# A change to a kernel

A Trainium2 kernel in raw Bass. Each change is traced through the code before it is run; then its result is given, and at the end why.

## The inputs

From the reference program:

~~~python
kernel_name = 'mk_dlrm_tower_d1_rec_r8_9929d6'
~~~

The reference program's inputs, by name, type and shape:

~~~text
dense_ctx: float32 [1024, 16]
ids: int32 [1024, 32]
tbl_0: float32 [12500, 32]
tbl_1: float32 [1250, 32]
tbl_2: float32 [125000, 32]
tbl_3: float32 [12500, 32]
tbl_4: float32 [12500, 32]
tbl_5: float32 [12500, 32]
tbl_6: float32 [1000, 32]
tbl_7: float32 [125000, 32]
tbl_8: float32 [125000, 32]
tbl_9: float32 [12500, 32]
tbl_10: float32 [1000, 32]
tbl_11: float32 [1000, 32]
tbl_12: float32 [1000, 32]
tbl_13: float32 [1000, 32]
tbl_14: float32 [1000, 32]
tbl_15: float32 [1250, 32]
tbl_16: float32 [125000, 32]
tbl_17: float32 [1250, 32]
tbl_18: float32 [1000, 32]
tbl_19: float32 [125000, 32]
tbl_20: float32 [125000, 32]
tbl_21: float32 [125000, 32]
tbl_22: float32 [1000, 32]
tbl_23: float32 [1250, 32]
tbl_24: float32 [1250, 32]
tbl_25: float32 [12500, 32]
tbl_26: float32 [1250, 32]
tbl_27: float32 [1250, 32]
tbl_28: float32 [1000, 32]
tbl_29: float32 [1000, 32]
tbl_30: float32 [1000, 32]
tbl_31: float32 [1250, 32]
W_top1: float32 [145, 512]
b_top1: float32 [512]
W_top2: float32 [512, 256]
b_top2: float32 [256]
W_top3: float32 [256, 1]
L0_rec_W0: float32 [128, 1024]
L0_rec_b0: float32 [128]
L0_rec_W1: float32 [128, 2048]
L0_rec_b1: float32 [128]
L0_rec_W2: float32 [1, 2048]
L0_rec_b2: float32 [1]
~~~

## The kernel

This version passes the check below.

~~~python
from contextlib import ExitStack
import concourse.bass as bass
from concourse import mybir
F32 = mybir.dt.float32
F32R = mybir.dt.float32r
I32 = mybir.dt.int32
ALU = mybir.AluOpType
ACT = mybir.ActivationFunctionType
AX_X = mybir.AxisListType.X
P = 128
BANK = 512
BATCH, FIELDS, DIM = 1024, 32, 32
HID = 64
CHUNK = 1024
ROWS = CHUNK // DIM
CHUNKS = BATCH * DIM // CHUNK
QUADS = P // FIELDS
PART = CHUNK // QUADS
GATHERS = PART // DIM
ROLLS = 4
H_ROLL = 16
UNROLL = 4
PAIR = 2
PAIRS0 = ROLLS // PAIR
PAIRS1 = ROLLS
RING = 3
SPLIT_RING = 2
PLAIN_U, PLAIN_B = (1,), 3
DENSE = 16
TOP1, TOP2 = 512, 256
M1, M2 = TOP1 // P, TOP2 // P
def x_shift(quad, b):
    return ROLLS * quad + b
def first0(c):
    return (c - 1) * (PAIRS0 + PAIRS1) + PAIRS0 if not isinstance(c, int) or c > 0 else 0
def first1(c):
    return c * (PAIRS0 + PAIRS1) + PAIRS0 + (0 if is_last(c) else PAIRS0)
def slot0(c):
    return first0(c) % RING if isinstance(c, int) else first0(1) % RING
def slot1(c):
    return first1(c) % RING if isinstance(c, int) else first1(1) % RING
def is_plain(u, b):
    return u in PLAIN_U and b == PLAIN_B
def splits_before(group, u, b):
    in_group = [not is_plain(v, k) for v in range(UNROLL) for k in range(PAIRS1)]
    return group * sum(in_group) + sum(in_group[:u * PAIRS1 + b])
def is_last(c):
    return isinstance(c, int) and c == CHUNKS - 1
def not_first(c, n=1):
    return not isinstance(c, int) or c >= n
assert (PAIRS0 + PAIRS1) % RING == 0 and PAIRS1 % SPLIT_RING == 0
def build_tower(nc, gather_ids, row_base, table, w0, w0_swapped, w1_whole, w1_split, w2, b0, b1, b2,
                dense_t, wt1a, wt1b, bt1, wt2, bt2, wt3, out):
    with ExitStack() as ctx:
        def sb(name, shape, dt=F32):
            return ctx.enter_context(nc.sbuf_tensor(name, shape, dt))
        def psum(name, cols):
            return ctx.enter_context(nc.psum_tensor(name, [P, cols], F32))
        def sem(name):
            return ctx.enter_context(nc.semaphore(name))
        x_dram = nc.dram_tensor("x_dram", [CHUNKS, 2, FIELDS, CHUNK], F32).ap()
        w0_sb = sb("w0_sb", [P, ROLLS, P])
        w16_sb = sb("w16_sb", [P, QUADS, P], F32R)
        w1_plain = sb("w1_plain", [P, PAIR, P])
        w1_sb = sb("w1_sb", [P, PAIRS1 * PAIR, P])
        w1_hi = sb("w1_hi", [P, PAIRS1 * PAIR, P], F32R)
        w1_lo = sb("w1_lo", [P, PAIRS1 * PAIR, P], F32R)
        w2_sb = sb("w2_sb", [P, QUADS, HID])
        b0_sb = sb("b0_sb", [P, 1])
        b1_sb = sb("b1_sb", [P, 1])
        b2_sb = sb("b2_sb", [P, 1])
        half_ones = sb("half_ones", [P, FIELDS])
        wt1a_sb = sb("wt1a_sb", [P, TOP1])
        wt1b_sb = sb("wt1b_sb", [P, TOP1])
        wt2_sb = sb("wt2_sb", [P, M1, TOP2])
        wt3_sb = sb("wt3_sb", [P, M2])
        bt1_sb = sb("bt1_sb", [P, M1])
        bt2_sb = sb("bt2_sb", [P, M2])
        ids_sb = sb("ids_sb", [P, CHUNKS * GATHERS], I32)
        base_sb = sb("base_sb", [P, UNROLL * GATHERS], I32)
        rows_sb = sb("rows_sb", [P, UNROLL * GATHERS], I32)
        table_warm = sb("table_warm", [P, 1])
        gathered = sb("gathered", [P, UNROLL, PART])
        x_part = sb("x_part", [P, 2, PART])
        x_part16 = sb("x_part16", [P, 2, PART])
        x_base = sb("x_base", [P, 2, CHUNK])
        x_roll = sb("x_roll", [P, 2, ROLLS, CHUNK])
        h_roll = sb("h_roll", [P, 2, ROLLS, CHUNK])
        raw16 = sb("raw16", [P, PART])
        hi16 = sb("hi16", [P, PART], F32R)
        lo16 = sb("lo16", [P, PART], F32R)
        prod = sb("prod", [P, RING, PAIR, CHUNK])
        raw = sb("raw", [P, PAIR, CHUNK])
        prod_hi = sb("prod_hi", [P, SPLIT_RING, PAIR, CHUNK], F32R)
        prod_lo = sb("prod_lo", [P, SPLIT_RING, PAIR, CHUNK], F32R)
        direct = sb("direct", [P, 2, CHUNK])
        h2 = sb("h2", [P, 2, BANK])
        h2v = sb("h2v", [P, UNROLL, BANK])
        z2_sb = sb("z2_sb", [P, BANK])
        z2_sum = sb("z2_sum", [P, CHUNKS // UNROLL * (BANK // DIM)])
        top_a = sb("top_a", [P, BATCH])
        top_b = sb("top_b", [P, BATCH])
        w0_swap = h2v[:, 0, :].rearrange("p (t n) -> p t n", n=P)
        w16_raw = h2v[:, 1, :].rearrange("p (t n) -> p t n", n=P)
        w1_raw = h2v[:, 2:4, :].rearrange("p a (t n) -> p (a t) n", n=P)
        w16_swap = z2_sb[:, :].rearrange("p (t n) -> p t n", n=P)
        w16_rest = h2[:, 0, :].rearrange("p (t n) -> p t n", n=P)
        mlp1 = h_roll[:, 0, :, :]
        mlp2 = x_roll[:, 0, 0:M2, :]
        y_sb = direct[0:1, 0, :]
        z0_ps = psum("z0_ps", CHUNK)
        z1_ps = psum("z1_ps", CHUNK)
        v_ps = psum("v_ps", BANK)
        z2_ps = psum("z2_ps", BANK)
        mlp_ps = psum("mlp_ps", 2 * BANK)
        mlp_banks = [t[:, k * BANK:(k + 1) * BANK] for t in (z0_ps, z1_ps, mlp_ps) for k in range(2)]
        ids_loaded = sem("ids_loaded")
        rows_made = sem("rows_made")
        gather_done = [sem(f"gather_done{u}") for u in range(UNROLL)]
        x_stored = [sem(f"x_stored{s}") for s in range(2)]
        x_base_loaded = [sem(f"x_base_loaded{s}") for s in range(2)]
        x_part_loaded = [sem(f"x_part_loaded{s}") for s in range(2)]
        x_roll_loaded = [[sem(f"x_roll_loaded{s}_{b}") for b in range(ROLLS)] for s in range(2)]
        w0_loaded = sem("w0_loaded")
        w1_loaded = sem("w1_loaded")
        biases_loaded = sem("biases_loaded")
        mlp_loaded = sem("mlp_loaded")
        w16_loaded = sem("w16_loaded")
        w0_ready = sem("w0_ready")
        w16_summed = sem("w16_summed")
        w16_hi_ready = sem("w16_hi_ready")
        w16_rest_ready = sem("w16_rest_ready")
        w16_rest_placed = sem("w16_rest_placed")
        w16_ready = sem("w16_ready")
        w1_hi_ready = sem("w1_hi_ready")
        w1_ready = sem("w1_ready")
        ones_zeroed = sem("ones_zeroed")
        ones_ready = sem("ones_ready")
        top_b_zeroed = sem("top_b_zeroed")
        raw16_ready = sem("raw16_ready")
        hi16_ready = sem("hi16_ready")
        lo16_ready = sem("lo16_ready")
        prod_ready = sem("prod_ready")
        prod_used = sem("prod_used")
        raw_ready = sem("raw_ready")
        hi_ready = sem("hi_ready")
        lo_ready = sem("lo_ready")
        split_used = sem("split_used")
        v_done = sem("v_done")
        z2_done = sem("z2_done")
        h1_ready = sem("h1_ready")
        h1_rolled = [[sem(f"h1_rolled{s}_{a}") for a in range(1, ROLLS)] for s in range(2)]
        direct0_ready = sem("direct0_ready")
        direct1_ready = sem("direct1_ready")
        h2_ready = sem("h2_ready")
        h2v_ready = sem("h2v_ready")
        direct_summed = sem("direct_summed")
        z2_relu = sem("z2_relu")
        z2_summed = sem("z2_summed")
        z2_row = sem("z2_row")
        mlp_done = sem("mlp_done")
        mlp_relu = sem("mlp_relu")
        y_ready = sem("y_ready")
        y_stored = sem("y_stored")
        def wait(eng, s, value):
            if not isinstance(value, int) or value > 0:
                eng.wait_ge(s, value)
        def settled(eng, value):
            return value if isinstance(value, int) else eng.snap(eng.to_reg(value))
        def over_chunks(eng, step):
            groups = CHUNKS // UNROLL
            for u in range(UNROLL):
                step(u, u, 0)
            with eng.Fori(1, groups - 1) as group:
                for u in range(UNROLL):
                    step(group * UNROLL + u, u, group)
            for u in range(UNROLL):
                step((groups - 1) * UNROLL + u, u, groups - 1)
        def rows_of_z2(eng, half):
            eng.wait_ge(z2_summed, CHUNKS // UNROLL)
            row = top_b[0:1, :].rearrange("p (g u h r) -> p u h g r", u=UNROLL, h=2, r=BANK // DIM)
            for u in range(UNROLL):
                p = FIELDS * u + half
                eng.dma_start(row[:, u, half, :, :], z2_sum[p:p + 1, :].rearrange("p (g r) -> p g r", r=BANK // DIM)
                              ).then_inc(z2_row, 16)
        block = ctx.enter_context(nc.Block())
        @block.gpsimd
        def _(pool):
            nc.gpsimd.memset(half_ones[:, :], 0.0).then_inc(ones_zeroed, 1)
            pool.wait_ge(ones_zeroed, 1)
            nc.gpsimd.memset(half_ones[0:HID, 0:1], 1.0).then_inc(ones_ready, 1)
            nc.gpsimd.memset(half_ones[HID:P, 1:2], 1.0).then_inc(ones_ready, 1)
            pool.wait_ge(ids_loaded, 32)
            pool.wait_ge(ones_ready, 2)
            def gather_group(group):
                cols = UNROLL * GATHERS
                made = settled(pool, group + 1)
                for u in range(UNROLL):
                    wait(pool, gather_done[u], 16 * GATHERS * group)
                    if not isinstance(group, int):
                        pool.wait_ge(x_stored[u % 2], 16 * (group * UNROLL + u - UNROLL - u % 2 + 2))
                nc.gpsimd.tensor_tensor(rows_sb[:, :], ids_sb[:, bass.ds(group * cols, cols)], base_sb[:, :],
                                        ALU.add).then_inc(rows_made, 1)
                pool.wait_ge(ids_loaded, 32)
                pool.wait_ge(rows_made, made)
                for u in range(UNROLL):
                    for g in range(GATHERS):
                        col = u * GATHERS + g
                        nc.gpsimd.indirect_dma_start(
                            gathered[:, u, g * DIM:(g + 1) * DIM], None, table,
                            bass.IndirectOffsetOnAxis(ap=rows_sb[:, col:col + 1], axis=0),
                        ).then_inc(gather_done[u], 16)
            gather_group(0)
            with pool.Fori(1, CHUNKS // UNROLL) as group:
                gather_group(group)
        @block.sync
        def _(sp):
            def store_x(c, u):
                at = c * (2 * FIELDS * CHUNK)
                sp.wait_ge(gather_done[u], 16 * GATHERS * ((c - u) // UNROLL + 1) if isinstance(c, int)
                           else (c - u) * (16 * GATHERS // UNROLL) + 16 * GATHERS)
                for copy in range(2):
                    to = bass.AP(x_dram.tensor, at + copy * (FIELDS * CHUNK),
                                 [[PART, QUADS], [CHUNK, FIELDS], [1, PART]])
                    sp.dma_start(to, gathered[:, u, :]).then_inc(x_stored[u % 2], 16)
            def load_x(c, u):
                s = u % 2
                at = c * (2 * FIELDS * CHUNK)
                reuses = not_first(c, 2)
                stored = settled(sp, 16 * (c - s + 2))
                if reuses:
                    before = settled(sp, c - 1)
                    products0_before = settled(sp, first0(c - 2) + PAIRS0)
                    products1_before = [settled(sp, first1(c - 2) + b + 1) for b in range(ROLLS)]
                sp.wait_ge(x_stored[s], stored)
                if reuses:
                    sp.wait_ge(v_done, before)
                    sp.wait_ge(raw16_ready, before)
                    sp.wait_ge(prod_ready, products0_before)
                sp.dma_start(x_base[:, s, :], bass.AP(x_dram.tensor, at, [[0, QUADS], [CHUNK, FIELDS], [1, CHUNK]])
                             ).then_inc(x_base_loaded[s], 16)
                for b in range(ROLLS):
                    if reuses:
                        sp.wait_ge(prod_ready, products1_before[b])
                    src = bass.AP(x_dram.tensor, at + x_shift(0, b) * CHUNK,
                                  [[x_shift(1, 0) * CHUNK, QUADS], [CHUNK, FIELDS], [1, CHUNK]])
                    sp.dma_start(x_roll[:, s, b, :], src).then_inc(x_roll_loaded[s][b], 16)
                    if b == PAIR - 1:
                        sp.dma_start(x_part[:, s, :], bass.AP(x_dram.tensor, at,
                                                              [[PART, QUADS], [CHUNK, FIELDS], [1, PART]])
                                     ).then_inc(x_part_loaded[s], 16)
                        sp.dma_start(x_part16[:, s, :], bass.AP(x_dram.tensor, at + FIELDS // 2 * CHUNK,
                                                                [[PART, QUADS], [CHUNK, FIELDS], [1, PART]])
                                     ).then_inc(x_part_loaded[s], 16)
            def step(c, u, group):
                store_x(c, u)
                load_x(c, u)
            sp.dma_start(ids_sb[:, :], gather_ids).then_inc(ids_loaded, 16)
            over_chunks(sp, step)
            sp.wait_ge(top_b_zeroed, 1)
            rows_of_z2(sp, 1)
        @block.vector
        def _(dve):
            nc.vector.memset(top_b[:, :], 0.0).then_inc(top_b_zeroed, 1)
            dve.wait_ge(w0_loaded, 32)
            nc.vector.tensor_tensor(w0_sb[:, :, :], w0_sb[:, :, :], w0_swap, ALU.add).then_inc(w0_ready, 1)
            dve.wait_ge(w16_loaded, 32)
            nc.vector.tensor_tensor(w16_raw, w16_raw, w16_swap, ALU.add).then_inc(w16_summed, 1)
            dve.wait_ge(w16_summed, 1)
            nc.vector.tensor_copy(w16_sb[:, :, :], w16_raw).then_inc(w16_hi_ready, 1)
            dve.wait_ge(w16_hi_ready, 1)
            nc.vector.tensor_tensor(w16_rest, w16_raw, w16_sb[:, :, :], ALU.subtract).then_inc(w16_rest_ready, 1)
            def twice(ap):
                return ap.unsqueeze(1).to_broadcast([P, PAIR, CHUNK])
            def whole(n, slot, in0, in1):
                wait(dve, prod_used, n - RING + 1)
                nc.vector.tensor_tensor(prod[:, slot % RING, :, :], in0, in1, ALU.mult).then_inc(prod_ready, 1)
            def products0(c, u):
                s = u % 2
                dve.wait_ge(x_part_loaded[s], (c - s + 2) * 16)
                wait(dve, lo16_ready, c)
                nc.vector.tensor_tensor(raw16[:, :], x_part[:, s, :], x_part16[:, s, :], ALU.mult
                                        ).then_inc(raw16_ready, 1)
                dve.wait_ge(x_base_loaded[s], (c - s + 2) * 8)
                for k in range(PAIRS0):
                    for b in range(k * PAIR, (k + 1) * PAIR):
                        dve.wait_ge(x_roll_loaded[s][b], (c - s + 2) * 8)
                    whole(first0(c) + k, slot0(c) + k, twice(x_base[:, s, :]), x_roll[:, s, k * PAIR:(k + 1) * PAIR, :])
                    if k == 0:
                        dve.wait_ge(hi16_ready, c + 1)
                        nc.vector.tensor_tensor(lo16[:, :], raw16[:, :], hi16[:, :], ALU.subtract
                                                ).then_inc(lo16_ready, 1)
            def split_product(c, u, group, b):
                for a in range(PAIR, ROLLS):
                    dve.wait_ge(h1_rolled[u % 2][a - 1], (c - u % 2 + 2) * 16)
                before_plain = is_plain(u, b - 1) if b else is_plain((u - 1) % UNROLL, PAIRS1 - 1)
                wait(dve, split_used if before_plain else lo_ready, c * PAIRS1 + b)
                nc.vector.tensor_tensor(raw[:, :, :], h_roll[:, u % 2, PAIR:2 * PAIR, :], twice(x_roll[:, u % 2, b, :]),
                                        ALU.mult).then_inc(lo_ready if is_plain(u, b) else raw_ready, 1)
            def split_rest(c, u, group, b):
                slot = b % SPLIT_RING
                if is_plain(u, b):
                    return
                dve.wait_ge(hi_ready, splits_before(group, u, b) + 1)
                nc.vector.tensor_tensor(prod_lo[:, slot, :, :], raw[:, :, :], prod_hi[:, slot, :, :],
                                        ALU.subtract).then_inc(lo_ready, 1)
            def layer2(c, u, group):
                dve.wait_ge(v_done, c + 1)
                dve.wait_ge(h2_ready, 2 * (c + 1))
                wait(dve, z2_done, group)
                nc.vector.tensor_tensor(h2v[:, u, :], v_ps[:, :], h2[:, u % 2, :], ALU.mult).then_inc(h2v_ready, 1)
            def sum_direct(c, u):
                dve.wait_ge(direct0_ready, c + 1)
                dve.wait_ge(direct1_ready, c + 1)
                nc.vector.tensor_reduce(top_a[:, bass.ds(c * ROWS, ROWS)],
                                        direct[:, u % 2, :].rearrange("p (r d) -> p r d", d=DIM),
                                        AX_X, ALU.add).then_inc(direct_summed, 1)
            def sum_z2(group):
                dve.wait_ge(z2_relu, group + 1)
                cols = BANK // DIM
                nc.vector.tensor_reduce(z2_sum[:, bass.ds(group * cols, cols)],
                                        z2_sb[:, :].rearrange("p (r d) -> p r d", d=DIM),
                                        AX_X, ALU.add).then_inc(z2_summed, 1)
            def step(c, u, group):
                s = u % 2
                if not is_last(c):
                    products0(c + 1, (u + 1) % UNROLL)
                dve.wait_ge(h1_ready, 2 * (c + 1))
                dve.wait_ge(h1_rolled[s][0], (c - s + 2) * 16)
                for b in range(ROLLS):
                    if not (isinstance(c, int) and c == b == 0):
                        split_product(c, u, group, b)
                    whole(first1(c) + b, slot1(c) + b, h_roll[:, s, 0:PAIR, :], twice(x_roll[:, s, b, :]))
                    if (isinstance(c, int) and c == b == 0):
                        split_product(c, u, group, b)
                    if b == 1 and not_first(c):
                        layer2(c - 1, (u - 1) % UNROLL, group if u else group - 1)
                        sum_direct(c - 1, (u - 1) % UNROLL)
                    if b == 2 and u == 1 and not_first(c, UNROLL):
                        sum_z2(group - 1)
                    split_rest(c, u, group, b)
            dve.wait_ge(w16_rest_placed, 16 * QUADS)
            nc.vector.tensor_copy(w16_sb[:, :, :], w16_raw).then_inc(w16_ready, 1)
            products0(0, 0)
            dve.wait_ge(w1_loaded, 64)
            nc.vector.tensor_copy(w1_hi[:, :, :], w1_raw).then_inc(w1_hi_ready, 1)
            dve.wait_ge(w1_hi_ready, 1)
            nc.vector.tensor_tensor(w1_lo[:, :, :], w1_raw, w1_hi[:, :, :], ALU.subtract).then_inc(w1_ready, 1)
            over_chunks(dve, step)
            layer2(CHUNKS - 1, UNROLL - 1, CHUNKS // UNROLL - 1)
            sum_direct(CHUNKS - 1, UNROLL - 1)
            sum_z2(CHUNKS // UNROLL - 1)
        @block.tensor
        def _(pe):
            def mm(*args, **kw):
                return nc.tensor.matmul(*args, **kw)
            def over_banks(ps, weights, tile, start=False, stop=False):
                for j in range(CHUNK // BANK):
                    cols = slice(j * BANK, (j + 1) * BANK)
                    last = mm(ps[:, cols], weights, tile[:, cols], start=start, stop=stop)
                return last
            def whole(ps, n, slot, weights, start=False, stop=False):
                pe.wait_ge(prod_ready, n + 1)
                over_banks(ps, weights[:, 0, :], prod[:, slot % RING, 0, :], start=start)
                return over_banks(ps, weights[:, 1, :], prod[:, slot % RING, 1, :], stop=stop).then_inc(prod_used, 1)
            def split(ps, c, u, b, stop=False):
                pe.wait_ge(lo_ready, c * PAIRS1 + b + 1)
                slot = b % SPLIT_RING
                for k in range(PAIR):
                    if is_plain(u, b):
                        last = over_banks(ps, w1_plain[:, k, :], raw[:, k, :],
                                          stop=stop and k == PAIR - 1)
                        continue
                    t = b * PAIR + k
                    over_banks(ps, w1_hi[:, t, :], prod_hi[:, slot, k, :])
                    over_banks(ps, w1_hi[:, t, :], prod_lo[:, slot, k, :])
                    last = over_banks(ps, w1_lo[:, t, :], prod_hi[:, slot, k, :], stop=stop and k == PAIR - 1)
                return last.then_inc(split_used, 1)
            def layer0(c, u):
                wait(pe, h1_ready, 2 * c)
                wait(pe, direct0_ready, c)
                whole(z0_ps, first0(c), slot0(c), w0_sb[:, 0:PAIR, :], start=True)
                pe.wait_ge(lo16_ready, c + 1)
                for q in range(QUADS):
                    for part in (hi16, lo16):
                        mm(z0_ps[:, q * PART:(q + 1) * PART], w16_sb[:, q, :], part[:, :], start=False, stop=False)
                for k in range(1, PAIRS0):
                    whole(z0_ps, first0(c) + k, slot0(c) + k, w0_sb[:, k * PAIR:(k + 1) * PAIR, :],
                          stop=k == PAIRS0 - 1)
            def layer2_v(c, u):
                wait(pe, h2v_ready, c)
                for q in range(QUADS):
                    half, at = divmod(q * PART, BANK)
                    last = mm(v_ps[half * HID:(half + 1) * HID, at:at + PART], w2_sb[:, q, :],
                              x_part[:, u % 2, :], start=True, stop=True)
                last.then_inc(v_done, 1)
            def layer2_sum(h2v_count, z2_relu_count):
                pe.wait_ge(h2v_ready, h2v_count)
                wait(pe, z2_relu, z2_relu_count)
                for u in range(UNROLL):
                    last = mm(z2_ps[FIELDS * u:FIELDS * (u + 1), :], half_ones[:, :], h2v[:, u, :],
                              start=True, stop=True)
                last.then_inc(z2_done, 1)
            def step(c, u, group):
                if not is_last(c):
                    layer0(c + 1, (u + 1) % UNROLL)
                wait(pe, h2_ready, 2 * c)
                wait(pe, direct1_ready, c)
                for b in range(ROLLS):
                    whole(z1_ps, first1(c) + b, slot1(c) + b, w1_sb[:, b * PAIR:(b + 1) * PAIR, :], start=b == 0)
                    split(z1_ps, c, u, b, stop=b == ROLLS - 1)
                    if b == 1:
                        layer2_v(c, u)
                    if b == 2 and u == 0 and not_first(c):
                        layer2_sum(c, group - 1)
            pe.wait_ge(w0_ready, 1)
            pe.wait_ge(w16_ready, 1)
            layer0(0, 0)
            pe.wait_ge(w1_ready, 1)
            pe.wait_ge(ones_ready, 2)
            over_chunks(pe, step)
            layer2_sum(CHUNKS, CHUNKS // UNROLL - 1)
            halves = BATCH // BANK
            banks = len(mlp_banks)
            def free_bank(n):
                wait(pe, mlp_relu, n - banks + 1)
                return mlp_banks[n % banks]
            def top1_a(n):
                j, m = divmod(n, M1)
                mm(free_bank(n), wt1a_sb[:, m * P:(m + 1) * P], top_a[:, j * BANK:(j + 1) * BANK],
                   start=True, stop=False)
            def top1_b(n):
                j, m = divmod(n, M1)
                mm(mlp_banks[n % banks], wt1b_sb[:, m * P:(m + 1) * P], top_b[:, j * BANK:(j + 1) * BANK],
                   start=False, stop=True).then_inc(mlp_done, 1)
            pe.wait_ge(mlp_loaded, 16 * 7)
            pe.wait_ge(direct_summed, CHUNKS)
            pe.wait_ge(h2_ready, 2 * CHUNKS)
            for n in range(banks):
                top1_a(n)
            pe.wait_ge(z2_row, 16 * 2 * UNROLL)
            for n in range(halves * M1):
                if n >= banks:
                    top1_a(n)
                top1_b(n)
            n = halves * M1
            for j in range(halves):
                pe.wait_ge(mlp_relu, (j + 1) * M1)
                for m in range(M2):
                    to = free_bank(n)
                    for k in range(M1):
                        last = mm(to, wt2_sb[:, k, m * P:(m + 1) * P],
                                  mlp1[:, k, j * BANK:(j + 1) * BANK], start=k == 0, stop=k == M1 - 1)
                    last.then_inc(mlp_done, 1)
                    n += 1
            for j in range(halves):
                pe.wait_ge(mlp_relu, halves * M1 + (j + 1) * M2)
                to = free_bank(n)
                for k in range(M2):
                    last = mm(to[0:1, :], wt3_sb[:, k:k + 1],
                              mlp2[:, k, j * BANK:(j + 1) * BANK], start=k == 0, stop=k == M2 - 1)
                last.then_inc(mlp_done, 1)
                n += 1
        @block.scalar
        def _(act):
            act.dma_start(base_sb[:, :], row_base).then_inc(ids_loaded, 16)
            act.dma_start(b0_sb[:, :], b0).then_inc(biases_loaded, 16)
            act.dma_start(w0_sb[:, :, :], w0[:, 0:ROLLS, :]).then_inc(w0_loaded, 16)
            act.dma_start(w0_swap, w0_swapped[:, 0:ROLLS, :]).then_inc(w0_loaded, 16)
            act.dma_start(w16_raw, w0[:, ROLLS:, :]).then_inc(w16_loaded, 16)
            act.dma_start(w16_swap, w0_swapped[:, ROLLS:, :]).then_inc(w16_loaded, 16)
            act.dma_start(b1_sb[:, :], b1).then_inc(biases_loaded, 16)
            act.dma_start(b2_sb[:, :], b2).then_inc(biases_loaded, 16)
            act.dma_start(w1_raw, w1_split).then_inc(w1_loaded, 16)
            act.dma_start(w1_sb[:, :, :], w1_whole).then_inc(w1_loaded, 16)
            act.dma_start(w1_plain[:, :, :], w1_split[:, PLAIN_B * PAIR:(PLAIN_B + 1) * PAIR, :]).then_inc(w1_loaded, 16)
            act.dma_start(w2_sb[:, :, :], w2).then_inc(w1_loaded, 16)
            act.dma_start(wt1a_sb[:, :], wt1a).then_inc(mlp_loaded, 16)
            act.dma_start(wt1b_sb[:, :], wt1b).then_inc(mlp_loaded, 16)
            act.dma_start(wt2_sb[:, :, :], wt2).then_inc(mlp_loaded, 16)
            act.dma_start(wt3_sb[:, :], wt3).then_inc(mlp_loaded, 16)
            act.dma_start(bt1_sb[:, :], bt1).then_inc(mlp_loaded, 16)
            act.dma_start(bt2_sb[:, :], bt2).then_inc(mlp_loaded, 16)
            act.wait_ge(top_b_zeroed, 1)
            act.dma_start(top_b[1:1 + DENSE, :], dense_t).then_inc(mlp_loaded, 16)
            def relu0(c, u):
                s = u % 2
                act.wait_ge(prod_used, first0(c) + PAIRS0)
                if not_first(c, 2):
                    act.wait_ge(prod_ready, first1(c - 2) + PAIRS1)
                for half in range(2):
                    nc.scalar.activation(h_roll[half * HID:(half + 1) * HID, s, 0, :], z0_ps[0:HID, :], ACT.Relu,
                                         bias=b0_sb[0:HID, :]).then_inc(h1_ready, 1)
                wait(act, direct_summed, c - 1)
                nc.scalar.activation(direct[0:HID, s, :], z0_ps[HID:P, :], ACT.Relu,
                                     bias=b0_sb[HID:P, :]).then_inc(direct0_ready, 1)
                act.wait_ge(h1_ready, 2 * (c + 1))
                for a in range(1, ROLLS):
                    r = H_ROLL * a
                    act.dma_start(h_roll[0:P - r, s, a, :], h_roll[r:P, s, 0, :]).then_inc(h1_rolled[s][a - 1], 16)
                    act.dma_start(h_roll[P - r:P, s, a, :], h_roll[0:r, s, 0, :]).then_inc(h1_rolled[s][a - 1], 16)
            def relu1(c, u):
                s = u % 2
                act.wait_ge(split_used, (c + 1) * PAIRS1)
                wait(act, h2v_ready, c - 1)
                for half in range(2):
                    nc.scalar.activation(h2[half * HID:(half + 1) * HID, s, :],
                                         z1_ps[0:HID, half * BANK:(half + 1) * BANK], ACT.Relu,
                                         bias=b1_sb[0:HID, :]).then_inc(h2_ready, 1)
                nc.scalar.activation(direct[HID:P, s, :], z1_ps[HID:P, :], ACT.Relu,
                                     bias=b1_sb[HID:P, :]).then_inc(direct1_ready, 1)
            def relu2(done, summed):
                act.wait_ge(z2_done, done)
                wait(act, z2_summed, summed)
                nc.scalar.activation(z2_sb[:, :], z2_ps[:, :], ACT.Relu, bias=b2_sb[:, :]).then_inc(z2_relu, 1)
            def round_products(c, u, group, b):
                if is_plain(u, b):
                    return
                act.wait_ge(raw_ready, splits_before(group, u, b) + 1)
                wait(act, split_used, c * PAIRS1 + b + 1 - SPLIT_RING)
                nc.scalar.copy(prod_hi[:, b % SPLIT_RING, :, :], raw[:, :, :]).then_inc(hi_ready, 1)
            def round_pairs16(c):
                act.wait_ge(raw16_ready, c + 1)
                if not_first(c):
                    act.wait_ge(prod_used, first0(c - 1) + PAIRS0)
                nc.scalar.copy(hi16[:, :], raw16[:, :]).then_inc(hi16_ready, 1)
            def step(c, u, group):
                if not is_last(c):
                    round_pairs16(c + 1)
                round_products(c, u, group, 0)
                if not_first(c):
                    relu1(c - 1, (u - 1) % UNROLL)
                round_products(c, u, group, 1)
                if not is_last(c):
                    relu0(c + 1, (u + 1) % UNROLL)
                round_products(c, u, group, 2)
                round_products(c, u, group, 3)
                if u == 0 and not_first(c):
                    relu2(group, group - 1)
            act.wait_ge(biases_loaded, 48)
            nc.scalar.activation(table_warm[:, :], b0_sb[:, :], ACT.Relu)
            act.wait_ge(w16_rest_ready, 1)
            for q in range(QUADS):
                rows = slice(q * FIELDS + FIELDS // 2, (q + 1) * FIELDS)
                act.dma_start(w16_raw[rows, q, :], w16_rest[rows, q, :]).then_inc(w16_rest_placed, 16)
            round_pairs16(0)
            relu0(0, 0)
            over_chunks(act, step)
            relu1(CHUNKS - 1, UNROLL - 1)
            relu2(CHUNKS // UNROLL, CHUNKS // UNROLL - 1)
            rows_of_z2(act, 0)
            act.wait_ge(mlp_loaded, 16 * 7)
            act.wait_ge(prod_ready, first1(CHUNKS - 1) + PAIRS1)
            n = 0
            halves = BATCH // BANK
            for j in range(halves):
                for m in range(M1):
                    act.wait_ge(mlp_done, n + 1)
                    nc.scalar.activation(mlp1[:, m, j * BANK:(j + 1) * BANK],
                                         mlp_banks[n % len(mlp_banks)], ACT.Relu,
                                         bias=bt1_sb[:, m:m + 1]).then_inc(mlp_relu, 1)
                    n += 1
            for j in range(halves):
                for m in range(M2):
                    act.wait_ge(mlp_done, n + 1)
                    nc.scalar.activation(mlp2[:, m, j * BANK:(j + 1) * BANK],
                                         mlp_banks[n % len(mlp_banks)], ACT.Relu,
                                         bias=bt2_sb[:, m:m + 1]).then_inc(mlp_relu, 1)
                    n += 1
            for j in range(halves):
                act.wait_ge(mlp_done, n + 1)
                nc.scalar.copy(y_sb[:, j * BANK:(j + 1) * BANK],
                               mlp_banks[n % len(mlp_banks)][0:1, :]).then_inc(y_ready, 1)
                n += 1
            act.wait_ge(y_ready, halves)
            act.dma_start(out.rearrange("b o -> o b"), y_sb[:, :]).then_inc(y_stored, 16)
            act.wait_ge(y_stored, 16)
def lay_out(inputs):
    import numpy as np
    a = {k: np.asarray(v) for k, v in inputs.items()}
    tables = [a[f"tbl_{f}"] for f in range(FIELDS)]
    first_row = np.cumsum([0] + [t.shape[0] for t in tables[:-1]]).astype(np.int32)
    r = np.arange(P)
    quad, i = r // FIELDS, r % FIELDS
    arrays = {"table": np.concatenate(tables, axis=0)}
    arrays["gather_ids"] = a["ids"].reshape(CHUNKS, QUADS, GATHERS, FIELDS).transpose(1, 3, 0, 2).reshape(P, -1)
    arrays["row_base"] = np.repeat(first_row[i][:, None], UNROLL * GATHERS, axis=1)
    w0 = a["L0_rec_W0"].reshape(P, FIELDS, FIELDS)
    w0_tiles = np.zeros((P, ROLLS + QUADS, P), w0.dtype)
    w0_swapped = np.zeros_like(w0_tiles)
    for b in range(ROLLS):
        j = (i + x_shift(quad, b)) % FIELDS
        w0_tiles[:, b, :] = w0[:, i, j].T
        keep = r[i != j]
        w0_swapped[keep, b, :] = w0[:, j[keep], i[keep]].T
    low = np.arange(FIELDS // 2)
    for q in range(QUADS):
        for rows in (q * FIELDS + low, q * FIELDS + low + FIELDS // 2):
            w0_tiles[rows, ROLLS + q, :] = w0[:, low, low + FIELDS // 2].T
            w0_swapped[rows, ROLLS + q, :] = w0[:, low + FIELDS // 2, low].T
    arrays["w0"], arrays["w0_swapped"] = w0_tiles, w0_swapped
    w1 = a["L0_rec_W1"].reshape(P, HID, FIELDS)
    for name, copies in (("w1_whole", range(0, PAIR)), ("w1_split", range(PAIR, ROLLS))):
        arrays[name] = np.stack([w1[:, (r + H_ROLL * k) % HID, (i + x_shift(quad, b)) % FIELDS].T
                                 for b in range(ROLLS) for k in copies], axis=1)
    w2 = a["L0_rec_W2"].reshape(HID, FIELDS)
    w2_tiles = np.zeros((P, QUADS, HID), w2.dtype)
    for q in range(QUADS):
        w2_tiles[q * FIELDS:(q + 1) * FIELDS, q, :] = w2.T
    arrays["w2"] = w2_tiles
    arrays["b0"], arrays["b1"] = a["L0_rec_b0"][:, None], a["L0_rec_b1"][:, None]
    arrays["b2"] = np.repeat(a["L0_rec_b2"][:, None], P, axis=0)
    arrays["dense_t"] = a["dense_ctx"].T
    arrays["wt1a"] = a["W_top1"][:P]
    arrays["wt1b"] = np.pad(a["W_top1"][P:], ((0, P - 1 - DENSE), (0, 0)))
    arrays["bt1"] = a["b_top1"].reshape(M1, P).T
    arrays["wt2"] = a["W_top2"].reshape(M1, P, TOP2).transpose(1, 0, 2)
    arrays["bt2"] = a["b_top2"].reshape(M2, P).T
    arrays["wt3"] = a["W_top3"].reshape(M2, P).T
    return {k: np.ascontiguousarray(v) for k, v in arrays.items()}
_ORDER = ["gather_ids", "row_base", "table", "w0", "w0_swapped", "w1_whole", "w1_split", "w2", "b0", "b1", "b2",
          "dense_t", "wt1a", "wt1b", "bt1", "wt2", "bt2", "wt3"]
def kernel(**inputs):
    import numpy as _np
    import concourse.bacc as _bacc
    from concourse import mybir as _mybir
    from concourse.bass_utils import run_bass_kernel_spmd as _run
    nc = _bacc.Bacc("TRN2", target_bir_lowering=False, num_devices=1)
    laid = lay_out(inputs)
    arrays, args = {}, []
    for name in _ORDER:
        arrays[f"in_{name}"] = laid[name]
        args.append(nc.dram_tensor(f"in_{name}", laid[name].shape, _mybir.dt.from_np(laid[name].dtype),
                                   kind="ExternalInput").ap())
    out = nc.dram_tensor("out_y", (BATCH, 1), _mybir.dt.from_np(_np.dtype("float32")), kind="ExternalOutput").ap()
    build_tower(nc, *args, out)
    r = _run(nc, [arrays], core_ids=[0])
    return r.results[0]["out_y"]
~~~

## The check

Each version is built for the chip and then run in the instruction-level simulator with its race detector on. The run must end, and the outputs must be finite and agree with the reference within bounds. A version can fail by a data race, a semaphore race, a deadlock, NaN or inf, wrong values, a read of memory that it has not written, or a refusal by the build. The simulator fills memory that was never written with NaN and refuses most reads of bytes that still belong to an earlier tile. The race detector takes semaphore waits and drains, with what follows from them, as order. Queue order serves between TensorE's matmuls and transposes, except in the row-tile case below; on another engine it does not order a compute instruction's write after an earlier compute instruction's read, whatever the distance. It also counts as data races, when nothing orders them, two engines on one PSUM bank and 32-partition quadrant, reads included; two matmuls from different row tiles of one tiling mode into one bank and quadrant; and two Pool instructions in which different Q7 cores both read or both write the same 16 partitions, the cores being counted from each operand's start partition. A wait on an engine's compute instruction covers its earlier compute instructions. Most reads of SBUF or PSUM bytes last written under another tensor's name are refused, padding included.

## Change 1, to the kernel above

~~~diff
--- before.py
+++ after.py
@@ -25,7 +25,7 @@
 PAIRS1 = ROLLS
 RING = 3
 SPLIT_RING = 2
-PLAIN_U, PLAIN_B = (1,), 3
+PLAIN_U, PLAIN_B = (), 3
 DENSE = 16
 TOP1, TOP2 = 512, 256
 M1, M2 = TOP1 // P, TOP2 // P
@@ -333,12 +333,13 @@
                     whole(first1(c) + b, slot1(c) + b, h_roll[:, s, 0:PAIR, :], twice(x_roll[:, s, b, :]))
                     if (isinstance(c, int) and c == b == 0):
                         split_product(c, u, group, b)
+                    split_rest(c, u, group, b)
                     if b == 1 and not_first(c):
                         layer2(c - 1, (u - 1) % UNROLL, group if u else group - 1)
+                    if b == 2 and not_first(c):
                         sum_direct(c - 1, (u - 1) % UNROLL)
-                    if b == 2 and u == 1 and not_first(c, UNROLL):
+                    if b == 3 and u == 1 and not_first(c, UNROLL):
                         sum_z2(group - 1)
-                    split_rest(c, u, group, b)
             dve.wait_ge(w16_rest_placed, 16 * QUADS)
             nc.vector.tensor_copy(w16_sb[:, :, :], w16_raw).then_inc(w16_ready, 1)
             products0(0, 0)
~~~

### Trace

1. Hunks in order.
   - `PLAIN_U` becomes `()`. `is_plain` is then always False. This touches `splits_before`, `raw`, `prod_hi`, `prod_lo`, `raw_ready`, `hi_ready`, `lo_ready`, `split_used`, and `w1_plain` (loaded, no longer read).
   - In the DVE `step`, `split_rest` moves ahead of `layer2`, in every trip.
   - `sum_direct(c - 1)` moves from b == 1 to b == 2, after `split_rest(c, u, group, 2)`. It reads `direct` and increments `direct_summed`.
   - `sum_z2(group - 1)` moves from b == 2 to b == 3, after `split_rest` of b = 3. It increments `z2_summed`.

2. Counts with no plain product. `splits_before(group, u, b)` sums 16 entries per group, so it gives 16·group + 4u + b = 4c + b. At c = 0, b = 3 it is 3; at c = 1 (u = 1), b = 3 it is 7; at c = 5 (group 1, u = 1), b = 0 it is 20. Every product now increments `raw_ready`, `hi_ready` and `lo_ready` once each, and each wait on `raw_ready` and `hi_ready` asks for 4c + b + 1. PE waits `lo_ready` at `c * PAIRS1 + b + 1`, the same number. The counts agree.

3. Is `raw` overwritten while still read? `split_product` now always takes `wait(dve, ... lo_ready, c * PAIRS1 + b)`. The last `lo_ready` comes from the subtract, which itself waited `hi_ready`, so both the ACT copy and the DVE read are over. PE no longer reads `raw`. This closes.

4. Split slots. ACT writes `prod_hi` after `split_used` reaches 4c + b − 1, which covers the matmuls two products back on the same slot. `prod_lo` is written after `hi_ready`, which follows that wait. At c = 1, b = 3 the slot is 1, used by b = 1, and the wait asks 6, which is b = 1's count. The `w1_loaded` wait for 64 still matches four DMAs. `w1_hi` and `w1_lo` already cover all eight tiles, so t = 6 and 7 exist. This closes.

5. `layer2` after `split_rest(1)`. Does ACT reach `round_products(c, 1)` without it? ACT goes through `relu1(c - 1)` first, with `split_used` at 4c and `h2v_ready` at c − 2. Both come from DVE step c − 1 or earlier and PE step c − 1. At c = 1: `split_used` at 4 and a skipped wait. So `hi_ready` 6 can arrive, `split_rest` of b = 1 finishes, and `layer2(0)` runs with `h2_ready` 2. No cycle here.

6. Later `sum_direct` against the writers of `direct`. `relu1(c')` writes `direct[HID:P, s]` with no wait on `direct_summed`, which raises a race question. ACT ran `relu0(c')` one step before, with `wait(act, direct_summed, c' - 1)`, covering `sum_direct(c' - 2)`, the last reader of that half. Order holds.

7. That same wait raises a progress question: what does ACT hold back while it stands there? ACT `step(c)` runs in order `round_products(c, 1)`, `relu0(c + 1)`, `round_products(c, 2)`. In `relu0(c + 1)` the line is `wait(act, direct_summed, c - 1)` with its argument c + 1, so it asks for c.
   - c = 0: `relu0(1)` asks 0 and `wait` emits nothing. DVE does no `sum_direct` in step 0. Step 0 passes.
   - c = 1: `relu0(2)` asks `direct_summed` >= 1. The first increment is `sum_direct(0)`, issued in DVE step 1 at b == 2.
   - In that trip `split_rest(1, 1, 0, 2)` now stands first, with `dve.wait_ge(hi_ready, splits_before(...) + 1)` = 4 + 2 + 1 = 7.
   - `hi_ready` counts 4 from chunk 0, then 5 and 6 from `round_products(1, 0)` and `(1, 1)`. The seventh is `round_products(1, 2)`, which ACT issues only after `relu0(2)`.

   ACT waits for DVE's `sum_direct(0)`, and DVE waits for ACT's copy of b = 2. In the code before the change, `sum_direct` stood at b == 1, behind only `hi_ready` 5, so ACT was released.

8. Can anything else break the ring? `direct_summed` is incremented only in `sum_direct`; `hi_ready` only in `round_products`. ACT's queue is strict FIFO by the Trainium skill (PSUM page, on engine and sequencer instructions), and its waits stand in program order, so no later copy slips ahead. PE then stalls in its step 1 on `lo_ready` 7. The cycle does not depend on timing.

9. `sum_z2` at b = 3, u = 1. It needs `z2_relu` = group, from `relu2` in ACT step u = 0, before ACT's step u = 1. `relu2(group, group - 1)` asks `z2_summed` of earlier groups only. This placement has no cycle of its own, though the run never gets there.

10. Weighing. The counts and reuse of `raw`, `prod_hi` and `prod_lo` hold, and no unordered access appears in chunks 0 and 1 before the stall. The forecast is a deadlock in chunk 1: ACT at `direct_summed` >= 1 inside `relu0(2)`, DVE at `hi_ready` >= 7 inside `split_rest`, on every schedule.

Verdict before the run: it deadlocks (chance of passing: 2 in 100).

### Result

The version deadlocked.

~~~text
DeadlockException: Deadlock detected!
simulate(): machine quiescent with 42 timeline(s) still parked — deadlock:
  core 0 I-177: parked on SemWait { wait: SyncWait { sync_type: semaphore, id: 106, ant_name: Some("x_stored0"), wait_mode: sem_ge_reg, wait_value: None, wait_reg: Some("Pool_tmp_173") }, receive_overhead_ns: 8 }
  core 0 I-1793: parked on SemWait { wait: SyncWait { sync_type: semaphore, id: 143, ant_name: Some("lo_ready"), wait_mode: sem_ge_imm, wait_value: Some(7), wait_reg: None }, receive_overhead_ns: 29 }
~~~

## Trying a fix

Step 7 found this ring. The message's `lo_ready` value 7, on I-1793, is the PE stall of step 8; I-177 is Pool's wait on `x_stored0`, held up downstream. `sum_direct` must precede the b = 2 `split_rest`; b == 1, after `layer2`, supplies that and keeps `split_rest` early.

~~~diff
--- before.py
+++ after.py
@@ -337,5 +337,4 @@
                     if b == 1 and not_first(c):
                         layer2(c - 1, (u - 1) % UNROLL, group if u else group - 1)
-                    if b == 2 and not_first(c):
                         sum_direct(c - 1, (u - 1) % UNROLL)
                     if b == 3 and u == 1 and not_first(c, UNROLL):
~~~

At c = 1, `sum_direct(0)` now follows `hi_ready` 6, which ACT supplies before `relu0(2)`. Its `direct0_ready` and `direct1_ready` waits need only `relu0(0)` and `relu1(0)`, already issued, so `direct_summed` 1 releases ACT and `hi_ready` 7 follows. No count or allocation changes. The remaining risk is a later fault hidden by the stall, in `sum_z2` at b = 3 or the all-split counts; both recount cleanly. Chance of passing: 93 in 100.

The patched version passed the check.

The pass confirms that the ring is gone and that the empty `PLAIN_U`, the early `split_rest` and `sum_z2` at b == 3 run together in the simulator; the patched version was not run on a chip. No run tested those hunks alone. The patch cures the fault without adding a wait. It gives up the later place of `sum_direct`. The ring needed two moves together: `sum_direct` to b == 2, and `split_rest` ahead of it in that trip. By the printed code, `sum_direct` at b == 2 but ahead of `split_rest` would also break this ring; that order was not run.

## Why change 1 failed

The deciding rule comes from the code: each queue meets its waits in program order, and no instruction outside `sum_direct` and `round_products` increments the two semaphores of the ring. Before the change, `sum_direct` at b == 1 stood ahead of every wait for a copy that ACT issues after `relu0(c + 1, ...)`. A chip would hang too (not run).

The trace in hindsight. The forecast was right for the right cause. Steps 7 and 8 decided it, and both hold. Step 6 is false in one phrase: "ACT ran `relu0(c')` one step before". `relu1(c')` runs in ACT step c' + 1 and `relu0(c')` in step c' - 1, two steps before; its conclusion still holds, since the earlier wait covers `sum_direct(c' - 2)`. The pass of the patched version supports steps 2 to 5 and 9 in the simulator, since it keeps the empty `PLAIN_U`, `layer2` after `split_rest` and `sum_z2` at b == 3.

To carry over. When an increment comes to stand behind another wait on its queue, whether the increment or the wait was moved, find the engine that waits for that increment. Check whether the instruction that satisfies the newly preceding wait stands after that point in its queue, or depends on one that does, with the real counts of the first chunk where the wait is nonzero.
